# A change to a kernel

A Trainium2 kernel in raw Bass. Each change is traced through the code before it is run; then its result is given, and at the end why.

## The inputs

From the reference program:

~~~python
kernel_name = 'mk_adj_resnorm_d1_adj_128_269211'
_drawn_inputs = setup_inputs
def setup_inputs(seed: int = 0):
    np.random.seed(seed)
    _w = jnp.asarray
    def _rec_inputs():
        import jax
        import jax.numpy as jnp
        _gk = jax.random.key(seed)
        x = -9.806e-05 + 1 * jax.random.normal(jax.random.fold_in(_gk, 1), (8192, 128), jnp.float32)
        _a = jax.random.bernoulli(jax.random.fold_in(_gk, 2), 0.00390625, (8192, 8192))
        _a = jnp.logical_or(_a, jnp.eye(8192, dtype=bool))
        _af = _a.astype(jnp.float32)
        _af = _af * jax.random.uniform(jax.random.fold_in(_gk, 3), (8192, 8192), jnp.float32, 0.05, 1)
        adj = _af
        return x, adj
    x, adj = _rec_inputs()
    def _L0_gnn_setup():
        import jax, jax.numpy as jnp
        import numpy as np
        def _lap_mul(A, x):
            d = 1.0 / jnp.sqrt(jnp.sum(A, axis=-1))
            return d[:, None] * (A @ (d[:, None] * x))
        key = jax.random.key(seed)
        k1, k2, k3, k4, k5, k6 = jax.random.split(key, 6)
        N, D_IN, D_OUT = (4096, 128, 128)
        x = jax.random.normal(k1, (N, D_IN), dtype=jnp.float32)
        A = jax.random.uniform(k2, (N, N), dtype=jnp.float32)
        s1 = 1.0 / np.sqrt(D_IN)
        W1 = jax.random.uniform(k3, (D_IN, D_OUT), minval=-s1, maxval=s1, dtype=jnp.float32)
        b1 = jax.random.uniform(k4, (D_OUT,), minval=-s1, maxval=s1, dtype=jnp.float32)
        W2 = jax.random.uniform(k5, (D_IN, D_OUT), minval=-s1, maxval=s1, dtype=jnp.float32)
        b2 = jax.random.uniform(k6, (D_OUT,), minval=-s1, maxval=s1, dtype=jnp.float32)
        return {'x': x, 'A': A, 'W1': W1, 'b1': b1, 'W2': W2, 'b2': b2, 'sigma': 1, 'k': 4}
    _L0_gnn_all = _L0_gnn_setup()
    _L0_gnn_in = {k: v for k, v in _L0_gnn_all.items() if k in ('W1', 'b1', 'W2', 'b2', )}
    del _L0_gnn_all
    return {
        "x": x,
        "adj": adj,
        "L0_gnn_W1": _L0_gnn_in["W1"],
        "L0_gnn_b1": _L0_gnn_in["b1"],
        "L0_gnn_W2": _L0_gnn_in["W2"],
        "L0_gnn_b2": _L0_gnn_in["b2"],
    }
def setup_inputs(seed=0):
    import zlib
    import numpy as np
    out = dict(_drawn_inputs(seed))
    spreads = {}
    factors = {}
    for name, (base, spread) in spreads.items():
        noise = np.random.default_rng([zlib.crc32(name.encode()), seed]).standard_normal(out[name].shape)
        drawn = base * np.exp(spread * noise) if base else spread * noise
        out[name] = jnp.asarray(drawn.astype(out[name].dtype))
    for name, factor in factors.items():
        out[name] = (out[name] * factor).astype(out[name].dtype)
    return out
~~~

## The kernel

This version passes the check below. Parts that the changes do not touch are left out, as marked.

~~~python
import itertools
import numpy as np
import concourse.bass as bass
from concourse import mybir
from contextlib import ExitStack
F32 = mybir.dt.float32
F32R = mybir.dt.float32r
U32 = mybir.dt.uint32
ALU = mybir.AluOpType
ACT = mybir.ActivationFunctionType
AX = mybir.AxisListType.X
N, D, P = 8192, 128, 128
T = N // P
# ... lines 14 to 16 left out
KNN, TOP = 4, 8
GT = 8
G = T // GT
# ... lines 20 to 34 left out
LAST = (G - 1) * GT // TB
# ... lines 36 to 42 left out
LN_EPS, D2_EPS, SLOPE = 1e-5, 1e-10, 0.1
# ... lines 44 to 85 left out
def build(nc, x, at, W1, b1, W2, b2, consts, out, xs_dram, xh_dram, xl_dram, acc_dram):
# ... lines 87 to 102 left out
    def next_slot(n, may):
        def free_at(k):
            if now[k] is None:
# ... lines 106 to 124 left out
    with ctx:
        top_of = {"next": -(-nc.sbuf_base // 64) * 64}
        def sb(name, shape, dt=F32, at=None):
            if at is None:
# ... lines 129 to 132 left out
        def sem(name):
            return ctx.enter_context(nc.semaphore(name))
# ... lines 135 to 149 left out
        rowsum = sb("rowsum", [P, T])
        dsc = sb("dsc", [P, T])
        sq = sb("sq", [P, T])
        d2s = sb("d2s", [P, T])
        sval_t = sb("sval_t", [P, T * KNN])
        tiny = sb("tiny", [P, 5, GT])
        xs = R1[:, 0:N].rearrange("p (t d) -> p t d", d=D)
        cache = sb("cache", [P, SLOTS_A - SLOTS_2, TB, BC], at=top_of["zh"])
        slots_a = [ring[:, k] for k in range(SLOTS_B)]
        slots_a += [R1[:, N + k * SLOT:N + (k + 1) * SLOT].rearrange("p (k c) -> p k c", c=BC) for k in range(2)]
        slots_a += [cache[:, k] for k in range(SLOTS_A - SLOTS_2)]
        slots_a += [R1[:, k * SLOT:(k + 1) * SLOT].rearrange("p (k c) -> p k c", c=BC) for k in (2, 3)]
        slots_a += [R2[:, b * BC:b * BC + SLOT].rearrange("p (k c) -> p k c", c=BC) for b in SLOTS_Y.values()]
        total = R1[:, N + 2 * SLOT:N + 3 * SLOT]
        tmp = R1[:, 2 * N - SLOT:2 * N]
        half = tmp[:, 0:2 * BC]
        part = tmp[:, 3 * BC:4 * BC]
        e_raw = tmp[:, 0:SQH * P]
        y = tmp[:, 0:BC]
        zn = tmp[:, BC:2 * BC].rearrange("p (j d) -> p j d", j=TB)
        window = tmp[:, 2 * BC:2 * BC + WIN]
        junk = tmp[:, 2 * BC + 256:2 * BC + 256 + P]
        z2 = tmp[:, 3 * BC:4 * BC]
        score = [R1[:, 0:N], R1[:, N:2 * N]]
        raw = [ring[:, :].rearrange("p s k c -> p (s k c)")[:, i * PIECE:(i + 1) * PIECE]
               .rearrange("p (k c) -> p k c", k=PT) for i in range(RAW)]
        over = top_of["ring"] + RAW * PIECE * 4
        ah = sb("ah", [P, SPLIT, PT, BC], F32R, at=over)
        al = sb("al", [P, SPLIT, PT, BC], F32R, at=over + SPLIT * PIECE * 4)
        xgh = sb("xgh", [P, GT, D], F32R, at=over + 2 * SPLIT * PIECE * 4)
        acc = R2[:, 0:HB * BC]
        sq_row = R2[:, 0:NE // 2 * EC]
        at_ = [HB * BC]
        def cut(n):
            at_[0] += n
            return R2[:, at_[0] - n:at_[0]]
        xg = cut(GT * D).rearrange("p (j d) -> p j d", j=GT)
# ... lines 187 to 192 stand in the diff
        sidx = cut(T * KNN).bitcast(U32).rearrange("p (t m) -> p t m", t=T)
        assert at_[0] + GT * D <= N
        xgl = sb("xgl", [P, GT, D], F32R, at=top_of["R2"] + 4 * at_[0])
        xsh = sb("xsh", [P, T, D], F32R, at=top_of["zh"])
        xsl = sb("xsl", [P, T, D], F32R, at=top_of["zl"])
        over1 = top_of["R1"] + 4 * N
        ah_2 = [sb(f"ah_2{k}", [P, TB, BC], F32R, at=over1 + k * SLOT * 4) for k in range(2)]
        al_2 = [sb(f"al_2{k}", [P, TB, BC], F32R, at=top_of["R1"] + k * SLOT * 4) for k in range(2)]
        x_last = sb("x_last", [P, 2, 2, TB, D], F32R, at=over1 + 2 * SLOT * 4)
        def half_of_xs(part, q):
            if q >= B - 2:
                return x_last[:, q - (B - 2), part]
            return (xsh, xsl)[part][:, q * TB:(q + 1) * TB]
        spare = R2[:, (B - 1) * BC:B * BC]
        raw_t = [R1[:, k * SLOT:(k + 1) * SLOT].rearrange("p (k c) -> p k c", c=BC) for k in range(3)]
        for name, where in (("raw_sq", top_of["sqn"]), ("raw_z", top_of["zl"] + 3 * SLOT * 4),
                            ("raw_ring", top_of["ring"] + 3 * SLOT * 4)):
            raw_t.append(sb(name, [P, TB, BC], at=where)[:, :, :])
        def low_tile(t):
            return xsl[:, t] if t < (G - 2) * GT else xsh[:, t + GT]
        ah_t = [sb(f"ah_t{k}", [P, TB, BC], F32R, at=top_of["ring"] + k * SLOT * 4) for k in range(2)]
        al_t = [sb("al_t0", [P, TB, BC], F32R, at=top_of["ring"] + 2 * SLOT * 4),
                sb("al_t1", [P, TB, BC], F32R, at=top_of["R1"] + 3 * SLOT * 4)]
        bt = [N]
        def cut1(n):
            bt[0] += n
            return R1[:, bt[0] - n:bt[0]]
        gx = [cut1(TB * KNN * D).rearrange("p (j m d) -> p j m d", j=TB, m=KNN) for _ in range(2)]
        gs = [cut1(BC).rearrange("p (j d) -> p j d", j=TB) for _ in range(2)]
        yf = [cut1(BC) for _ in range(2)]
        xb = [cut1(BC).rearrange("p (j d) -> p j d", j=TB) for _ in range(2)]
# ... lines 224 to 260 left out
        dve = sem("dve")
        dve3 = sem("dve3")
        dve4 = sem("dve4")
        act1 = sem("act1")
        st_ok = sem("st_ok")
        gram = sem("gram")
        copied = sem("copied")
        placed = sem("placed")
        dist_ok = sem("dist_ok")
        near_ok = sem("near_ok")
        act3 = sem("act3")
        r2_ok = sem("r2_ok")
        root2_ok = sem("root2_ok")
        s_xn = sem("s_xn")
        xg_ok = sem("xg_ok")
        s_xg = sem("s_xg")
        s_xg_last = sem("s_xg_last")
        sq_rows = sem("sq_rows")
        sq_row_ok = sem("sq_row_ok")
        seeded = sem("seeded")
        s_acc = sem("s_acc")
        s_acc_in = sem("s_acc_in")
        ld_b = [sem(f"ld_b{s}") for s in range(RAW)]
        prodb = sem("prodb")
        flushed = sem("flushed")
        s_split = sem("s_split")
        s_xs = [sem(f"s_xs{k}") for k in range(2)]
        ld_t = [sem(f"ld_t{k}") for k in range(RAW_T)]
        rounded = sem("rounded")
        rest = sem("rest")
# ... lines 291 to 296 stand in the diff
        al_dve = sem("al_dve")
        prod_t = sem("prod_t")
        light_ok = sem("light_ok")
        s_gx = [sem(f"s_gx{k}") for k in range(2)]
        wt_ok = sem("wt_ok")
        gs_ok = sem("gs_ok")
        u_ok = sem("u_ok")
        yf_light = sem("yf_light")
        yf_heavy = sem("yf_heavy")
        v_ok = sem("v_ok")
        s_xb = [sem(f"s_xb{k}") for k in range(2)]
        var_ok = sem("var_ok")
        std_ok = sem("std_ok")
        out_ok = sem("out_ok")
        s_out = [sem(f"s_out{k}") for k in range(2)]
        block = ctx.enter_context(nc.Block())
        class Link:
            def __init__(self, eng, own, base):
                self.eng, self.own, self.base, self.n = eng, own, base, 0
            def __call__(self, ins):
                self.n += 1
                ins.then_inc(self.own, 1)
                self.eng.wait_ge(self.own, self.base + self.n)
        def hold(eng):
# ... lines 321 to 332 stand in the diff
        last_quad = {}
        def free_of_stage_1(eng, k):
            m = last_in[k]
            eng.wait_ge(rows_added, (B - 1) * (m // B) + max(m % B, 1))
            if one[m] in prod_at:
# ... lines 338 to 344 stand in the diff
            return isinstance(n, int) and n == 0
        n_light = [sum(b in LIGHTS for b in FIN[:f + 1]) for f in range(B)]
        n_heavy = [f + 1 - n_light[f] for f in range(B)]
        plain = [h >= LAST for b, h in tail]
        halved = [u for u in range(len(tail)) if not plain[u]]
        place_of = {u: n for n, u in enumerate(halved)}
        def wait_rest(eng, u):
            if place_of[u] < BY_POOL:
                eng.wait_ge(al_pool, place_of[u] + 1)
            else:
                eng.wait_ge(al_dve, place_of[u] - BY_POOL + 1)
        def wait_halves_free(eng, u):
            if place_of[u] >= 2:
                eng.wait_ge(prod_t, halved[place_of[u] - 2] + 1)
        def wait_yf(eng, f):
            if FIN[f] in LIGHTS:
                eng.wait_ge(yf_light, n_light[f])
            else:
                eng.wait_ge(yf_heavy, n_heavy[f])
        LATE, GAP, NP = 2, 4, HB * PIECES
        early, late = (HB - LATE) * PIECES, LATE * PIECES
        turn = [[[] for _ in range(NE)] for _ in range(GT)]
        for k in range(late):
            at_k = (2 * k + 1) * NE // late
            turn[at_k // NE][at_k % NE].append((2, early + k))
        for k in range(early):
            at_k = 2 * NE + GAP + ((k + 1) * ((GT - 2) * NE - GAP) - 1) // early
            turn[at_k // NE][at_k % NE].append((1, k))
        turn_last = [[[bk for bk in cell if bk[0] == 2] for cell in row] for row in turn]
        for k in range(NP):
            at_k = 2 * NE + GAP + ((k + 1) * ((GT - 2) * NE - GAP) - 1) // NP
            turn_last[at_k // NE][at_k % NE].append((1, k))
        def is_last(g):
            return isinstance(g, int) and g == G - 1
        def pieces_at(g, j, c):
            table = turn_last if isinstance(g, int) and g == G - 1 else turn
            return [(back, k) for back, k in table[j][c] if not isinstance(g, int) or g >= back]
        def has_next(g, back, k):
            return not (isinstance(g, int) and g == G - 1 and back == 1 and k == NP - 1)
        @block.sync
        def _(sp):
# ... lines 386 to 393 left out
            for n, (b, q) in enumerate(one + two):
                m = before_of[n]
                if m is not None and m >= n_one:
                    sp.wait_ge(al_ok, m - n_one + 1)
                elif m is None and SLOTS_A <= slot_of[n] < SLOTS_A + SLOTS_X:
                    sp.wait_ge(prod1, len(flat))
                    sp.wait_ge(xl_ok, len(halves))
                elif m is not None:
# ... lines 402 to 405 left out
                if n < n_one and n % B == B // 2:
                    tiles = slice(n // B * TB, (n // B + 1) * TB)
                    sp.dma_start(xs[:, tiles], x[:, tiles]).then_inc(s_x[n // B], 16)
# ... lines 409 to 411 left out
            def group_loads(g, first):
                for k in range(NP):
                    ib, p = k // PIECES, k % PIECES
                    if not first or k >= RAW:
                        sp.wait_ge(rest, g * NP + (k - RAW + 1))
                    half = p % (TB // PT) * PT
                    src = at[ib, bass.ds(g * (GT // TB) + p // (TB // PT), 1), :, half:half + PT, :]
                    sp.dma_start(raw[k % RAW], src.rearrange("o p k c -> p (o k) c")).then_inc(ld_b[k % RAW], 16)
                    if k == RAW - 1:
                        sp.wait_ge(xg_ok, g + 1)
                        dst = xs_dram[bass.ds(g * GT * P, GT * P)]
                        sp.dma_start(dst.rearrange("(t p) d -> p t d", p=P), xg).then_inc(s_xg, 16)
                        dst = xh_dram[bass.ds(g, 1)].rearrange("o p t d -> p (o t) d")
                        sp.dma_start(dst, xgh[:, :, :].bitcast(F32)).then_inc(s_split, 16)
                        dst = xl_dram[bass.ds(g, 1)].rearrange("o p t d -> p (o t) d")
                        sp.dma_start(dst, xgl[:, :, :].bitcast(F32)).then_inc(s_split, 16)
                        sp.wait_ge(s_xg, 16 * (g + 1))
                        sp.dma_start(xg, x[:, bass.ds((g + 1) * GT, GT)]).then_inc(s_xn, 16)
            group_loads(0, True)
            with sp.Fori(1, G - 1) as g:
# ... lines 432 to 439 left out
            def load_xs(g):
                low = g if g < G - 2 else G - 1
                sp.dma_start(xsh[:, g * GT:(g + 1) * GT].bitcast(F32), xh_dram[g]).then_inc(s_xs[g >= 2], 16)
                dst = (xsl if g < G - 2 else xsh)[:, low * GT:(low + 1) * GT].bitcast(F32)
                sp.dma_start(dst, xl_dram[g]).then_inc(s_xs[g >= 2], 16)
            sp.wait_ge(s_split, 32 * (G - 1))
            sp.wait_ge(placed, T - 1)
            for g in range(3):
                load_t(g)
                sp.wait_ge(gram, NE * (T - 1) + g + 1)
                load_xs(g)
            sp.wait_ge(gram, NE * T)
            load_t(3)
            load_t(4)
            for g in range(3, G - 1):
                load_xs(g)
            sp.wait_ge(prodb, NP * (G - 1))
            load_t(5)
            for u in range(RAW_T, len(tail)):
                load_t(u)
                if u == LAST - 2:
                    sp.wait_ge(s_acc, 16 * HB * (G - 1))
# ... lines 462 to 464 left out
        def _(pe):
            pe.wait_ge(const_ok, 1)
            started = [0] * B
            def product(b, q):
                n = load_at[b, q]
                first = started[b] == 0
# ... lines 471 to 473 left out
                if first and b >= YB:
                    pe.wait_ge(y_saved, b - YB + 1)
                for k in range(TB):
                    i = pe.matmul(PS[:, b % YB], xs[:, q * TB + k], slots_a[slot_of[n]][:, k],
                                  start=first and k == 0, stop=prod_at[b, q] == closed[b] and k == TB - 1)
# ... lines 479 to 540 left out
            def scores(g, j, c, first):
# ... lines 542 to 544 left out
                if first and j == 0 and c % (NE // 2) == 0:
                    pe.wait_ge(sqn_ok, 1 + c // (NE // 2))
                if first and j == 0:
                    pe.wait_ge(z2_ok, min(B, 2 * c + 4))
                    pe.wait_ge(zl_ok, min(B, 2 * c + 4))
                on_seed = is_seeded(first, j, c)
                if on_seed:
                    pe.wait_ge(seeded, NE // 2 * (GT * g + j) + c // 2 + 1 - NE // 2)
                elif not (first and j == 0 and c < 2):
# ... lines 554 to 574 left out
            def piece(g, k):
# ... lines 576 to 579 left out
                if p == 0:
                    if not (isinstance(g, int) and g == 0 and ib < 3):
                        pe.wait_ge(flushed, HB * g + ib - 2)
                    if ib == 0:
                        pe.wait_ge(xg_ok, g + 1)
# ... lines 585 to 598 left out
            def group_pe(g):
                for j in range(GT):
                    for c in range(NE):
                        scores(g, j, c, is_first(g))
                        if is_first(g) and (j, c) == (0, 0):
# ... lines 604 to 606 left out
                        if is_first(g) and (j, c) == (0, 1):
                            z_transposed(B - 1)
                            squares(B - 2)
                        if is_first(g) and (j, c) == (0, 2):
                            squares(B - 1)
                        if is_first(g) and (j, c) == (0, NE - 1):
# ... lines 613 to 619 left out
            with pe.Fori(3, G - 1) as g:
                group_pe(g)
            group_pe(G - 1)
            pe.wait_ge(copied, NE * T)
            pe.wait_ge(flushed, HB * (G - 1))
            def quad(u):
# ... lines 626 to 628 left out
                first, last = h == (LAST if light else 0), h == B - 1
                if first and light and b >= 2:
                    pe.wait_ge(light_ok, b - 1)
                if first and not light and b >= HB + 2:
                    pe.wait_ge(yf_heavy, b - HB - 1)
                if plain[u]:
                    pe.wait_ge(xg_ok, G)
                    pe.wait_ge(ld_t[u % RAW_T], 16 * (u // RAW_T + 1))
                    for k in range(TB):
                        i = pe.matmul(bank, xg[:, (h * TB + k) % GT], raw_t[u % RAW_T][:, k],
                                      start=first and k == 0, stop=last and k == TB - 1)
                    i.then_inc(prod_t, 1)
                    return
                pe.wait_ge(*((s_xs[0], 64) if h < 4 else (s_xs[1], 32 * (G - 3))))
                n = place_of[u]
                pe.wait_ge(rnd_t, n + 1)
                for k in range(TB):
                    t = h * TB + k
                    pe.matmul(bank, xsh[:, t], ah_t[n % 2][:, k], start=first and k == 0, stop=False)
# ... lines 648 to 679 left out
        def _(act):
# ... lines 681 to 688 left out
            for b in range(B):
# ... lines 690 to 693 left out
                act.activation(tiny[:, 0, 0:TB], rowsum[:, b * TB:(b + 1) * TB], ACT.Sqrt).then_inc(root_ok, 1)
                if b == B - 1:
                    high_half(B - 1)
                while saved < B and all(q <= b for r, q in flat if r == saved):
                    act.wait_ge(prod1, closed[saved])
                    for k, first in SLOTS_Y.items():
                        if first == saved:
# ... lines 701 to 706 left out
            def z_squares(pi):
                b = blocks2[pi]
                act.wait_ge(zn_ok, pi + 1)
                for j in range(TB):
                    if pi + j:
                        act.wait_ge(sq_ok, TB * pi + j)
                    act.activation(junk, zn[:, j], ACT.Square,
                                   accum_out=sq[:, b * TB + j:b * TB + j + 1]).then_inc(sq_ok, 1)
# ... lines 715 to 735 left out
            def s_of_distances(g):
                act.wait_ge(dist_ok, g + 1)
                act.activation(dist, dist, ACT.Sqrt).then_inc(act3, 1)
                act.wait_ge(act3, g + 1)
                act.activation(near, dist, ACT.Exp, scale=-0.5).then_inc(near_ok, 1)
            def root_of_sums(g):
                act.wait_ge(r2_ok, g + 1)
                act.activation(tiny[:, 1], tiny[:, 0], ACT.Sqrt).then_inc(root2_ok, 1)
# ... lines 744 to 758 left out
                act.activation(sq_row[:, i * EC:(i + 1) * EC],
                               PS[:, 2 * (i % 2):2 * (i % 2) + 2].rearrange("p b c -> p (b c)"),
                               ACT.Copy).then_inc(sq_row_ok, 1)
            def seed(i):
                act.activation(PS[:, 0:2].rearrange("p b c -> p (b c)"), sq_row[:, i * EC:(i + 1) * EC],
                               ACT.Copy).then_inc(seeded, 1)
            def group_act(g):
                first = isinstance(g, int) and g == 0
                for j in range(GT):
                    for c in range(NE):
                        if c == 0 and not (first and j < 2):
                            act.wait_ge(placed, GT * g + j - 1)
                        if c == 0 and first and j == 0:
                            act.wait_ge(prod2, len(two))
                            act.wait_ge(xl_ok, len(halves))
                        if c == 0 and first and j == 1:
                            act.wait_ge(sqs, B)
                        act.wait_ge(gram, NE * (GT * g + j) + c + 1)
                        act.activation(score[j % 2][:, c * EC:(c + 1) * EC],
                                       PS[:, 2 * (c % 2):2 * (c % 2) + 2].rearrange("p b c -> p (b c)"),
                                       ACT.Copy).then_inc(copied, 1)
                        if first and (j, c) == (0, NE - 1):
                            for i in range(NE // 2):
                                copy_squares(i)
                            act.wait_ge(sq_row_ok, NE // 2)
                            seed(0)
                        if c % 2 == 0 and not (first and j == 0) and (c < NE - 2 or not (is_last(g) and j == GT - 1)):
                            act.wait_ge(copied, NE * (GT * g + j) + c + 1)
                            seed((c // 2 + 1) % (NE // 2))
                        if first and (j, c) == (0, 0):
                            z_split(B - 2)
# ... lines 790 to 798 stand in the diff
                                round_piece(g - back, k + 1)
                            if k % PIECES == 0 and not (isinstance(g, int) and g == back and k == 0):
                                flush_unit(*((g - back, k // PIECES - 1) if k else (g - back - 1, HB - 1)))
            group_act(0)
            round_piece(0, 0)
            for g in (1, 2):
                group_act(g)
            with act.Fori(3, G - 1) as g:
                group_act(g)
            group_act(G - 1)
            flush_unit(G - 2, HB - 1)
            act.wait_ge(prodb, NP * (G - 1))
            def round_t(u):
                act.wait_ge(ld_t[u % RAW_T], 16 * (u // RAW_T + 1))
                wait_halves_free(act, u)
                act.activation(ah_t[place_of[u] % 2][:, :, :], raw_t[u % RAW_T], ACT.Copy).then_inc(rnd_t, 1)
            def load_xb(f):
                if f >= 2:
                    act.wait_ge(out_ok, f - 1)
                act.dma_start(xb[f % 2], x[:, FIN[f] * TB:(FIN[f] + 1) * TB]).then_inc(s_xb[f % 2], 16)
            def weigh(f, j):
                act.wait_ge(s_gx[f % 2], 16 * TB * KNN * (f // 2 + 1))
                t = FIN[f] * TB + j
                for m in range(KNN):
                    i = act.activation(gx[f % 2][:, j, m], gx[f % 2][:, j, m], ACT.Copy, scale=sval[:, t, m:m + 1])
                i.then_inc(wt_ok, 1)
            def heavy_y(f):
                act.wait_ge(u_ok, f + 1)
                if f >= 2:
                    act.wait_ge(v_ok, f - 1)
# ... lines 829 to 835 left out
            for u in range(len(tail)):
                if not plain[u]:
                    round_t(u)
                if u == BY_POOL:
                    s_of_distances(G - 1)
                if u == BY_POOL + 1:
                    root_of_sums(G - 1)
                    act.wait_ge(placed, T)
# ... lines 844 to 847 left out
                        weigh(f, u - FIN_AT[f] + 7)
                    if u == FIN_AT[f] + 1 and FIN[f] in HEAVIES:
                        heavy_y(f)
                    if u == FIN_AT[f] + 6:
                        root_var(f)
                    if u == FIN_AT[f] + 8:
                        store(f)
            heavy_y(B - 1)
            root_var(B - 1)
            store(B - 1)
            for k in range(2):
                act.wait_ge(s_out[k], 16 * B // 2)
        @block.gpsimd
        def _(pool):
            def stationary(g, j, first):
                if not (first and j < 2):
                    pool.wait_ge(gram, NE * (GT * g + j - 1))
                    hold(pool)
                t = (GT * g + j) * P
                pool.tensor_copy(zst[:, j % 2, 0], zh[:, bass.ds(t, P)]).then_inc(st_ok, 1)
                pool.tensor_copy(zst[:, j % 2, 1], zl[:, bass.ds(t, P)]).then_inc(st_ok, 1)
            def add_unit(g, ib):
                pool.wait_ge(flushed, HB * g + ib + 1)
                hold(pool)
                if is_first(g):
                    pool.dma_start(acc_dram[ib], flush).then_inc(s_acc, 16)
                else:
                    pool.dma_start(acc_dram[ib], flush, accum_op=ALU.add).then_inc(s_acc, 16)
            def rest_of_piece(g, k):
                n, k = NP * g + k, k % NP
# ... lines 878 to 883 stand in the diff
                pool.wait_ge(d2_ok, g + 1)
                hold(pool)
                pool.tensor_tensor(xg, xg, bcast(tiny[:, 4], D), ALU.mult).then_inc(xg_scaled, 1)
            def high_of_xg(g):
                if not is_first(g):
                    pool.wait_ge(prodb, NP * g)
                    hold(pool)
                    pool.wait_ge(s_split, 32 * g)
                    hold(pool)
                pool.wait_ge(xg_scaled, g + 1)
                hold(pool)
                pool.tensor_copy(xgh[:, :, :], xg).then_inc(xgh_ok, 1)
            def low_of_xg(g):
                pool.wait_ge(xgh_ok, g + 1)
                pool.tensor_tensor(xgl[:, :, :], xg, xgh[:, :, :].bitcast(F32), ALU.subtract).then_inc(xg_ok, 1)
            def group_pool(g):
                first = isinstance(g, int) and g == 0
                for j in range(GT):
                    if j < GT - 1:
                        stationary(g, j + 1, first)
# ... lines 904 to 909 stand in the diff
                            high_of_xg(g - 1)
                        if not first and (j, c) == (2, 2):
                            low_of_xg(g - 1)
                        for back, k in pieces_at(g, j, c):
                            if has_next(g, back, k):
                                rest_of_piece(g - back, k + 1)
                            if k % PIECES == 0 and not (isinstance(g, int) and g == back and k == 0):
                                add_unit(*((g - back, k // PIECES - 1) if k else (g - back - 1, HB - 1)))
            pool.wait_ge(z2_ok, 2 + GT // TB)
            pool.wait_ge(zl_ok, 2 + GT // TB)
            stationary(0, 0, True)
            group_pool(0)
            rest_of_piece(0, 0)
            for g in (1, 2):
                group_pool(g)
            with pool.Fori(3, G - 1) as g:
                group_pool(g)
            group_pool(G - 1)
            add_unit(G - 2, HB - 1)
            for u in range(BY_POOL):
                pool.wait_ge(rnd_t, u + 1)
                pool.tensor_tensor(al_t[u % 2][:, :, :], raw_t[u % RAW_T], ah_t[u % 2][:, :, :].bitcast(F32),
                                   ALU.subtract).then_inc(al_pool, 1)
            pool.wait_ge(xg_ok, G)
            dst = xs_dram[(G - 1) * GT * P:G * GT * P]
            pool.dma_start(dst.rearrange("(t p) d -> p t d", p=P), xg).then_inc(s_xg_last, 16)
            pool.wait_ge(idx_ok, G)
            pool.wait_ge(s_xg, 16 * (G - 1))
            pool.wait_ge(s_xg_last, 16)
            for f in range(B):
                if f >= 2:
                    pool.wait_ge(gs_ok, f - 1)
                for j in range(TB):
                    for m in range(KNN):
                        pool.indirect_dma_start(
                            gx[f % 2][:, j, m], None, xs_dram,
                            bass.IndirectOffsetOnAxis(ap=sidx[:, FIN[f] * TB + j, m:m + 1], axis=0))\
                            .then_inc(s_gx[f % 2], 16)
        @block.vector
        def _(v):
            link = Link(v, dve, 0)
            v.memset(ones[:, :], 1.0).then_inc(dve, 1)
            link.n += 1
            v.wait_ge(s_const, 16 * 8)
            link(v.tensor_copy(sel[:, :, :].rearrange("p k m -> p (k m)"), e_raw))
            v.sem_inc(const_ok, 1)
            def add_quad(b, i):
# ... lines 957 to 963 left out
                v.tensor_tensor(total.rearrange("p (k c) -> p k c", c=BC), other, slots_a[slot_of[n]], ALU.add)\
                 .then_inc(rows_added, 1)
            def add_tiles(b):
                v.wait_ge(rows_added, (B - 1) * (b + 1))
                link(v.tensor_tensor(half, total[:, 0:2 * BC], total[:, 2 * BC:4 * BC], ALU.add))
                v.tensor_tensor(part, half[:, 0:BC], half[:, BC:2 * BC], ALU.add).then_inc(part_ok, 1)
            def read_sums(b):
                v.wait_ge(summed, b + 1)
                v.tensor_copy(rowsum[:, b * TB:(b + 1) * TB], PS[:, YB, 0:TB]).then_inc(sums_read, 1)
            def scale_xs(b):
# ... lines 974 to 976 left out
                newton(link, rowsum[:, cols], tiny[:, 0, 0:TB], tiny[:, 1, 0:TB], tiny[:, 2, 0:TB], dsc[:, cols])
                v.wait_ge(s_x[b], 16)
                v.tensor_tensor(xs[:, cols], xs[:, cols], bcast(dsc[:, cols], D), ALU.mult).then_inc(xs_ok, 1)
# ... lines 980 to 998 left out
            def make_y(pi):
# ... lines 1000 to 1006 left out
                else:
                    v.wait_ge(prod2, last_quad[b])
                    v.tensor_tensor(y, cols, PS[:, 2 + pi % 2], ALU.add).then_inc(y_ok, 1)
            def make_z(pi):
# ... lines 1011 to 1015 left out
                for j in range(TB):
                    t = b * TB + j
                    i = v.scalar_tensor_tensor(zn[:, j], PS[:, 4, j * P:(j + 1) * P], dsc[:, t:t + 1], b1r[:, :],
                                               ALU.mult, ALU.add)
                link(i)
                v.scalar_tensor_tensor(zn, zn, SLOPE, zn, ALU.mult, ALU.max).then_inc(zn_ok, 1)
            def make_zl(pi):
                b = blocks2[pi]
                cols = slice(b * BC, (b + 1) * BC)
                v.wait_ge(z2_ok, pi + 1)
                v.tensor_tensor(zl[:, cols], PS[:, 5], zh[:, cols].bitcast(F32), ALU.subtract).then_inc(zl_ok, 1)
            def rest_2(n):
                v.wait_ge(rnd_2, n + 1)
                if n < 2:
                    v.wait_ge(prod1, len(flat))
                else:
                    v.wait_ge(prod2, n - 1)
                v.tensor_tensor(al_2[n % 2][:, :, :], slots_a[slot_of[n_one + n]], ah_2[n % 2][:, :, :].bitcast(F32),
                                ALU.subtract).then_inc(al_ok, 1)
            def squares_split(h):
                v.wait_ge(sqs, SQH + 2 if h == 0 else B)
                link(v.tensor_copy(sqn[:, h], PS[:, 6 + h]))
                link(v.tensor_tensor(spare, PS[:, 6 + h], sqn[:, h].bitcast(F32), ALU.subtract))
                link(v.tensor_scalar(spare, spare, masks[:, 1:2], None, ALU.mult))
                link(v.scalar_tensor_tensor(sqn[:, h], sqn[:, h].bitcast(F32), masks[:, 0:1], spare, ALU.mult, ALU.add))
                v.sem_inc(sqn_ok, 1)
            for n in range(len(two)):
                rest_2(n)
                for pi in range(B):
                    if n == min(ends[pi] + 1, len(two) - 1):
                        make_y(pi)
                        if pi >= 1:
                            make_z(pi - 1)
                        if pi >= 2:
                            make_zl(pi - 2)
                        if blocks2[pi] == B - 5:
                            squares_split(0)
            make_z(B - 1)
# ... lines 1054 to 1117 stand in the diff
                group_dve(g)
            lt = Link(v, dve4, 0)
            def rest_t(u):
                n = place_of[u]
                v.wait_ge(rnd_t, n + 1)
                wait_halves_free(v, u)
                for k in range(TB):
                    i = v.tensor_tensor(al_t[n % 2][:, k], raw_t[u % RAW_T][:, k], ah_t[n % 2][:, k].bitcast(F32),
                                        ALU.subtract)
                i.then_inc(al_dve, 1)
            def light_sum(b):
                v.wait_ge(prod_t, tail.index((b, B - 1)) + 1)
                v.wait_ge(s_acc_in, 16)
                cols = acc[:, b * BC:(b + 1) * BC]
                v.tensor_tensor(cols, cols, PS[:, 2 + b % 2], ALU.add).then_inc(light_ok, 1)
            def neighbours(f):
                v.wait_ge(wt_ok, TB * (f + 1))
                lt(v.tensor_tensor(gx[f % 2][:, :, 0:2], gx[f % 2][:, :, 0:2], gx[f % 2][:, :, 2:4], ALU.add))
                if f >= 2:
                    v.wait_ge(u_ok, f - 1)
                v.tensor_tensor(gs[f % 2], gx[f % 2][:, :, 0], gx[f % 2][:, :, 1], ALU.add).then_inc(gs_ok, 1)
            def light_y(f):
                v.wait_ge(u_ok, f + 1)
                v.wait_ge(light_ok, FIN[f] + 1)
                if f >= 2:
                    v.wait_ge(v_ok, f - 1)
                v.tensor_tensor(yf[f % 2], PS[:, 4 + f % 2], acc[:, FIN[f] * BC:(FIN[f] + 1) * BC], ALU.add)\
                 .then_inc(yf_light, 1)
            def add_bias(f):
                v.wait_ge(s_xb[f % 2], 16 * (f // 2 + 1))
                lt(v.tensor_tensor(xb[f % 2], xb[f % 2], b2r[:, :].unsqueeze(1).to_broadcast([P, TB, D]), ALU.add))
            def residual(f):
                v.wait_ge(v_ok, f + 1)
                for j in range(TB):
                    t = FIN[f] * TB + j
                    i = v.scalar_tensor_tensor(xb[f % 2][:, j], PS[:, 6 + f % 2, j * P:(j + 1) * P], d2s[:, t:t + 1],
                                               xb[f % 2][:, j], ALU.mult, ALU.add)
                lt(i)
            def moments(f):
                for j in range(TB):
                    i = v.bn_stats(stats[f % 2][:, j], xb[f % 2][:, j])
                lt(i)
                for j in range(TB):
                    i = v.bn_aggr(mv[f % 2][:, j], stats[f % 2][:, j])
                lt(i)
                v.tensor_scalar(mv[f % 2][:, :, 1], mv[f % 2][:, :, 1], LN_EPS, None, ALU.add).then_inc(var_ok, 1)
            def normalize(f):
                v.wait_ge(std_ok, f + 1)
                lt(v.reciprocal(rstd[f % 2], rstd[f % 2]))
                if f >= 2:
                    v.wait_ge(s_out[f % 2], 16 * (f // 2))
                for j in range(TB):
# ... lines 1170 to 1182 stand in the diff
                for b in LIGHTS:
                    if u == tail.index((b, B - 1)) + 2:
                        light_sum(b)
                for f in range(B):
                    if u == FIN_AT[f] - 3:
                        neighbours(f)
                    if u == FIN_AT[f] + 1 and FIN[f] in LIGHTS:
                        light_y(f)
                    if u == FIN_AT[f] + 2:
                        add_bias(f)
                    if u == FIN_AT[f] + 4:
                        residual(f)
                    if u == FIN_AT[f] + 5:
                        moments(f)
                    if u == FIN_AT[f] + 6:
                        normalize(f)
            add_bias(B - 1)
            residual(B - 1)
            moments(B - 1)
            normalize(B - 1)
def kernel(x, adj, L0_gnn_W1, L0_gnn_b1, L0_gnn_W2, L0_gnn_b2):
    import concourse.bacc as bacc
    from concourse.bass_utils import run_bass_kernel_spmd
    adj = np.asarray(adj)
    at = np.ascontiguousarray(adj.reshape(B, BC, T // TB, TB, P).transpose(0, 2, 4, 3, 1))
    arrays = {
        "x": np.ascontiguousarray(np.asarray(x).reshape(T, P, D).transpose(1, 0, 2)), "at": at,
        "W1": np.ascontiguousarray(L0_gnn_W1), "b1": np.ascontiguousarray(L0_gnn_b1),
        "W2": np.ascontiguousarray(L0_gnn_W2), "b2": np.ascontiguousarray(L0_gnn_b2),
        "consts": constants(),
    }
    nc = bacc.Bacc("TRN2", target_bir_lowering=False, num_devices=1)
    ins = {k: nc.dram_tensor(k, a.shape, F32, kind="ExternalInput").ap() for k, a in arrays.items()}
    out = nc.dram_tensor("out", (P, T, D), F32, kind="ExternalOutput").ap()
    xs_dram = nc.dram_tensor("xs_dram", (N, D), F32, kind="Internal").ap()
    xh_dram, xl_dram = (nc.dram_tensor(n, (G, P, GT, D), F32, kind="Internal").ap() for n in ("xh_dram", "xl_dram"))
# ... lines 1219 to 1221 left out
    return np.ascontiguousarray(r.results[0]["out"].reshape(P, T, D).transpose(1, 0, 2)).reshape(N, D)
~~~

## The check

Each version is built for the chip and then run in the instruction-level simulator with its race detector on. The run must end, and the outputs must be finite and agree with the reference within bounds. A version can fail by a data race, a semaphore race, a deadlock, NaN or inf, wrong values, a read of memory that it has not written, or a refusal by the build. The simulator fills memory that was never written with NaN and refuses most reads of bytes that still belong to an earlier tile. The race detector takes semaphore waits and drains, with what follows from them, as order. Queue order serves between TensorE's matmuls and transposes, except in the row-tile case below; on another engine it does not order a compute instruction's write after an earlier compute instruction's read, whatever the distance. It also counts as data races, when nothing orders them, two engines on one PSUM bank and 32-partition quadrant, reads included; two matmuls from different row tiles of one tiling mode into one bank and quadrant; and two Pool instructions in which different Q7 cores both read or both write the same 16 partitions, the cores being counted from each operand's start partition. A wait on an engine's compute instruction covers its earlier compute instructions. Most reads of SBUF or PSUM bytes last written under another tensor's name are refused, padding included.

## Change 1, to the kernel above

~~~diff
--- before.py
+++ after.py
@@ -187,6 +187,7 @@
         flush = cut(BC)
         top = cut(GT * TOP).rearrange("p (j m) -> p j m", j=GT)
         place = cut(GT * TOP).bitcast(U32).rearrange("p (j m) -> p j m", j=GT)
+        pairs = cut(GT * 2).rearrange("p (j m) -> p j m", j=GT)
         dist = cut(GT * KNN).rearrange("p (j m) -> p j m", j=GT)
         near = cut(GT * KNN).rearrange("p (j m) -> p j m", j=GT)
         sval = sval_t[:, :].rearrange("p (t m) -> p t m", t=T)
@@ -291,6 +292,8 @@
         idx_ok = sem("idx_ok")
         xgh_ok = sem("xgh_ok")
         d2_ok = sem("d2_ok")
+        pool3 = sem("pool3")
+        taken = sem("taken")
         xg_scaled = sem("xg_scaled")
         rnd_t = sem("rnd_t")
         al_pool = sem("al_pool")
@@ -321,12 +324,12 @@
             eng.sem_inc(gate, 1)
         def bcast(ap, n):
             return ap.unsqueeze(len(ap.shape)).to_broadcast(list(ap.shape) + [n])
-        def newton(link, r, root, y0, a, y1):
-            link(nc.vector.reciprocal(y0, root))
-            link(nc.vector.tensor_tensor(a, y0, y0, ALU.mult))
-            link(nc.vector.tensor_tensor(a, a, r, ALU.mult))
-            link(nc.vector.tensor_scalar(a, a, -0.5, 1.5, ALU.mult, ALU.add))
-            link(nc.vector.tensor_tensor(y1, y0, a, ALU.mult))
+        def newton(link, r, root, y0, a, y1, eng=nc.vector):
+            link(eng.reciprocal(y0, root) if eng is nc.vector else eng.tensor_tensor(y0, root, r, ALU.divide))
+            link(eng.tensor_tensor(a, y0, y0, ALU.mult))
+            link(eng.tensor_tensor(a, a, r, ALU.mult))
+            link(eng.tensor_scalar(a, a, -0.5, 1.5, ALU.mult, ALU.add))
+            link(eng.tensor_tensor(y1, y0, a, ALU.mult))
         blocks2 = list(ORDER_2)
         ends = list(itertools.accumulate(sum(r == b for r, q in two) for b in blocks2))
         halves = range(1, B)
@@ -338,7 +341,7 @@
                 eng.wait_ge(prod1, prod_at[one[m]])
         for n, (b, q) in enumerate(two):
             last_quad[b] = n + 1
-        CHA, CHN, CHB = 2, 2, 8
+        CHAIN = 10
         def is_seeded(first, j, c):
             return c % 2 == 0 and not (first and j == 0)
         def is_first(n):
@@ -790,9 +793,9 @@
                             z_squares(B - 1)
                         if first and (j, c) == (0, 1):
                             z_split(B - 1)
-                        if not first and (j, c) == (1, 0):
+                        if not first and (j, c) == (1, 2):
                             s_of_distances(g - 1)
-                        if not first and (j, c) == (1, 4):
+                        if not first and (j, c) == (1, 5):
                             root_of_sums(g - 1)
                         for back, k in pieces_at(g, j, c):
                             if has_next(g, back, k):
@@ -878,6 +881,48 @@
                 pool.wait_ge(rounded, n + 1)
                 pool.tensor_tensor(al[:, k % SPLIT], raw[k % RAW], ah[:, k % SPLIT].bitcast(F32), ALU.subtract)\
                     .then_inc(rest, 1)
+            def take_first(g):
+                if not is_first(g):
+                    pool.wait_ge(near_ok, g)
+                    hold(pool)
+                pool.wait_ge(placed, GT * g + 1)
+                hold(pool)
+                pool.tensor_scalar(dist[:, 0:1], top[:, 0:1, 0:KNN], -2.0, None, ALU.mult)
+                pool.tensor_copy(sidx[:, bass.ds(g * GT, 1)], place[:, 0:1, 0:KNN]).then_inc(taken, 1)
+            def take_others(g):
+                lk = Link(pool, pool3, CHAIN * g)
+                pool.wait_ge(taken, g + 1)
+                hold(pool)
+                pool.wait_ge(placed, GT * (g + 1))
+                hold(pool)
+                lk(pool.tensor_scalar(dist[:, 1:GT], top[:, 1:GT, 0:KNN], -2.0, None, ALU.mult))
+                hold(pool)
+                lk(pool.tensor_tensor(dist, dist, bcast(sq[:, bass.ds(g * GT, GT)], KNN), ALU.add))
+                hold(pool)
+                pool.tensor_scalar(dist, dist, 0.0, D2_EPS, ALU.max, ALU.add).then_inc(dist_ok, 1)
+                pool.tensor_copy(sidx[:, bass.ds(g * GT + 1, GT - 1)], place[:, 1:GT, 0:KNN]).then_inc(idx_ok, 1)
+            def near_sums(g):
+                lk = Link(pool, pool3, CHAIN * g + 2)
+                tiles = bass.ds(g * GT, GT)
+                pool.wait_ge(near_ok, g + 1)
+                hold(pool)
+                lk(pool.tensor_tensor(pairs, near[:, :, 0:2], near[:, :, 2:4], ALU.add))
+                hold(pool)
+                lk(pool.tensor_tensor(tiny[:, 2], pairs[:, :, 0], pairs[:, :, 1], ALU.add))
+                hold(pool)
+                pool.tensor_tensor(tiny[:, 0], tiny[:, 2], rowsum[:, tiles], ALU.add).then_inc(r2_ok, 1)
+                pool.tensor_copy(sval[:, tiles], near)
+                pool.wait_ge(r2_ok, g + 1)
+                hold(pool)
+            def scale_of_rows(g):
+                lk = Link(pool, pool3, CHAIN * g + 4)
+                pool.wait_ge(root2_ok, g + 1)
+                hold(pool)
+                newton(lk, tiny[:, 0], tiny[:, 1], tiny[:, 3], tiny[:, 2], tiny[:, 4], pool)
+                hold(pool)
+                lk(pool.tensor_copy(d2s[:, bass.ds(g * GT, GT)], tiny[:, 4]))
+                assert 4 + lk.n == CHAIN
+                pool.sem_inc(d2_ok, 1)
             def scale_xg(g):
                 pool.wait_ge(s_xn, 16 * (g + 1))
                 hold(pool)
@@ -904,6 +949,14 @@
                     elif not (isinstance(g, int) and g == G - 1):
                         stationary(g + 1, 0, False)
                     for c in range(NE):
+                        if not first and (j, c) == (1, 1):
+                            take_others(g - 1)
+                        if not first and (j, c) == (1, 4):
+                            near_sums(g - 1)
+                        if not first and (j, c) == (1, 7):
+                            scale_of_rows(g - 1)
+                        if (j, c) == (3, 0) and not is_last(g):
+                            take_first(g)
                         if not first and (j, c) == (2, 0):
                             scale_xg(g - 1)
                         if not first and (j, c) == (2, 1):
@@ -1054,64 +1107,40 @@
             make_zl(B - 2)
             make_zl(B - 1)
             squares_split(1)
-            K3 = GT + CHA + CHB
-            def base3(g):
-                return K3 * g - (0 if is_first(g) else CHA + CHB)
             def find(g, j):
-                before = 0 if is_first(g) else CHA if j == 0 else CHA + CHB
-                between = 0 if is_first(g) or j else CHN
                 v.wait_ge(copied, NE * (GT * g + j + 1))
                 hold(v)
+                if not is_first(g) and j < 2:
+                    v.wait_ge((taken, idx_ok)[j], g)
+                    hold(v)
                 v.max(top[:, j], score[j % 2]).then_inc(dve3, 1)
-                v.wait_ge(dve3, base3(g) + before + j + 1)
+                v.wait_ge(dve3, GT * g + j + 1)
                 hold(v)
-                if between:
-                    near_sums(g - 1, Link(v, dve3, base3(g) + CHA + 1))
-                    hold(v)
                 v.max_index(place[:, j], top[:, j], score[j % 2]).then_inc(placed, 1)
-            def chain_a(g):
-                lk = Link(v, dve3, base3(g + 1))
-                v.wait_ge(placed, GT * (g + 1))
+            def last_chain_a(lk):
+                g = G - 1
+                v.wait_ge(xg_ok, g)
+                v.wait_ge(placed, T)
                 lk(v.tensor_scalar(dist, top[:, :, 0:KNN], -2.0, None, ALU.mult))
-                lk(v.tensor_tensor(dist, dist, bcast(sq[:, bass.ds(g * GT, GT)], KNN), ALU.add))
-                assert lk.n == CHA
+                lk(v.tensor_tensor(dist, dist, bcast(sq[:, g * GT:T], KNN), ALU.add))
                 v.tensor_scalar(dist, dist, 0.0, D2_EPS, ALU.max, ALU.add).then_inc(dist_ok, 1)
-                hold(v)
-                v.tensor_copy(sidx[:, bass.ds(g * GT, GT)], place[:, :, 0:KNN]).then_inc(idx_ok, 1)
-                v.wait_ge(idx_ok, g + 1)
-                hold(v)
-            def chain_b(g, behind):
-                lk = Link(v, dve3, base3(g + 1) + CHA + behind + CHN)
-                scale_of_rows(g, lk)
-                v.sem_inc(d2_ok, 1)
-                assert lk.n == CHB - CHN
-            def near_sums(g, lk):
-                tiles = bass.ds(g * GT, GT)
-                v.wait_ge(near_ok, g + 1)
+                v.tensor_copy(sidx[:, g * GT:T], place[:, :, 0:KNN]).then_inc(idx_ok, 1)
+            def last_near_sums(lk):
+                g = G - 1
+                v.wait_ge(near_ok, G)
                 lk(v.tensor_reduce(tiny[:, 2], near, AX, ALU.add))
-                v.tensor_tensor(tiny[:, 0], tiny[:, 2], rowsum[:, tiles], ALU.add).then_inc(r2_ok, 1)
-                v.wait_ge(r2_ok, g + 1)
-                hold(v)
-                lk(v.tensor_copy(sval[:, tiles], near))
-            def scale_of_rows(g, lk):
-                tiles, d2g = bass.ds(g * GT, GT), tiny[:, 4]
-                v.wait_ge(root2_ok, g + 1)
-                if not is_first(g):
-                    hold(v)
-                    v.wait_ge(xg_ok, g)
-                newton(lk, tiny[:, 0], tiny[:, 1], tiny[:, 3], tiny[:, 2], d2g)
-                hold(v)
-                lk(v.tensor_copy(d2s[:, tiles], d2g))
+                v.tensor_tensor(tiny[:, 0], tiny[:, 2], rowsum[:, g * GT:T], ALU.add).then_inc(r2_ok, 1)
+                v.wait_ge(r2_ok, G)
+                lk(v.tensor_copy(sval[:, g * GT:T], near))
+            def last_scale_of_rows(lk):
+                v.wait_ge(root2_ok, G)
+                newton(lk, tiny[:, 0], tiny[:, 1], tiny[:, 3], tiny[:, 2], tiny[:, 4])
+                lk(v.tensor_copy(d2s[:, (G - 1) * GT:T], tiny[:, 4]))
             def scale_last_xg(g):
                 v.wait_ge(s_xn, 16 * (g + 1))
                 v.tensor_tensor(xg, xg, bcast(tiny[:, 4], D), ALU.mult).then_inc(xg_ok, 1)
             def group_dve(g):
-                if not is_first(g):
-                    chain_a(g - 1)
-                find(g, 0)
-                if not is_first(g):
-                    chain_b(g - 1, 1)
-                for j in range(1, GT):
+                for j in range(GT):
                     find(g, j)
             group_dve(0)
             with v.Fori(1, G) as g:
@@ -1170,13 +1199,13 @@
                     i = v.tensor_scalar(res[f % 2][:, j], xb[f % 2][:, j], mv[f % 2][:, j, 0:1],
                                         rstd[f % 2][:, j:j + 1], ALU.subtract, ALU.mult)
                 i.then_inc(out_ok, 1)
-            chain_a(G - 1)
-            lk = Link(v, dve3, base3(G) + CHA)
+            lk = Link(v, dve3, T)
+            last_chain_a(lk)
             for u in range(BY_POOL, len(tail)):
                 if u == BY_POOL + 1:
-                    near_sums(G - 1, lk)
+                    last_near_sums(lk)
                 if u == BY_POOL + 2:
-                    scale_of_rows(G - 1, lk)
+                    last_scale_of_rows(lk)
                     scale_last_xg(G - 1)
                 if not plain[u]:
                     rest_t(u)
~~~

### Trace

1. The hunks in order.
 - `pairs`: 16 floats per partition, cut from R2 ahead of `dist`, `near`, `sidx` and `xgl`.
 - Semaphores `pool3` and `taken`.
 - `newton` gains `eng`; off the Vector engine it forms `y0` as `root / r`.
 - `CHA, CHN, CHB` become `CHAIN = 10`.
 - ACT: `s_of_distances` moves to (1,2), `root_of_sums` to (1,5).
 - Pool: new `take_first`, `take_others`, `near_sums`, `scale_of_rows`, touching `top`, `place`, `dist`, `sidx`, `near`, `pairs`, `tiny`, `sval`, `d2s`.
 - Pool calls: (1,1), (1,4), (1,7) for group g-1; (3,0) for g unless last.
 - DVE: `find` waits on `taken` or `idx_ok`; chains stay only for the last group.
 - Tail: Link base T, calls renamed.

2. Space. With P=128, T=64, GT=8, and BC=512 taken from one bank, the cuts after `acc` are 1024+512+64+64+16+32+32+256 = 2000 columns. Adding 1024 for `xgl` gives 3024, against 8192. The assert then needs HB·512 ≤ 5168; before it was ≤ 5184. No multiple of 512 lies between, so an assert that held still holds. The shift is 64 bytes, so alignment survives.

3. `CHAIN`. `take_others` links 2 (base 10g), `near_sums` 2 (base 10g+2), and `scale_of_rows` 5 in `newton` plus one copy (base 10g+4). That makes 10, as asserted. For g=0 the values run 1..10; for g=6, 61..70. Only Pool increments `pool3`.

4. DVE counts. `find` uses `dve3` at `GT * g + j + 1`: 1..8 in group 0, up to 64 in group 7. The tail's `Link(v, dve3, T)` continues from 64. The removed base arithmetic has no remaining user in the printed code.

5. Can `find` overwrite `top` or `place` before Pool reads them? For j=0, `v.wait_ge((taken, idx_ok)[j], g)` needs `take_first(g-1)`, whose increment sits on the `sidx` copy after the `dist` read. For j=1 it needs `idx_ok` ≥ g, on the last instruction of `take_others(g-1)`; j=2..7 come behind that wait. At g=7 both need 7, and Pool calls for groups 0..6 give 7. DVE's own earlier `max_index` reads of `top[:, j]` are ordered too: Pool waited on `placed` GT·(g-1)+1 and GT·g before those increments. The slots are safe.

6. `dist`. `take_first(g)` writes column 0 after `near_ok` ≥ g, so ACT's Exp for g-1 has read it. `take_others` waits `taken` ≥ g+1 before combining, so column 0 is complete across Pool instructions. The two in-place steps each follow a `pool3` wait, and the last increments `dist_ok`. The Trainium skill's GPSIMD page warns that consecutive Pool instructions are no barrier between Q7 cores; here every dependent pair has a semaphore wait, and all operands start at partition 0.

7. `near` and `sval`. The `sval` copy reads `near` with no increment. Could ACT's next Exp overtake it? ACT first waits `dist_ok`, incremented by a later Pool instruction; a wait covers earlier ones. For group 7 the increment is DVE's, after `v.wait_ge(xg_ok, g)` with g=7, which is Pool's `low_of_xg(6)`, later than every Pool chain. Closed.

8. `tiny`. Pool writes row 0 in `near_sums(g)`; ACT's earlier read finished before `root2_ok`, which Pool waited on in `scale_of_rows(g-1)`. Row 2 is read by the row-0 sum, and the trailing `pool.wait_ge(r2_ok, g + 1)` precedes `newton` reusing it. ACT writes row 1 after `r2_ok`, later than Pool's divide of the previous group. Row 4 is read by the `d2s` copy, linked, and by `scale_xg`, whose `xg_scaled` is waited on in `high_of_xg`. `pairs` is written by a linked add before its linked read.

9. First reads. `sq` comes from ACT in stage 2 and group 0; Pool's `placed` wait rests on DVE's `copied` wait, which is on later ACT work. `rowsum` comes from DVE before any `find`. `sidx` and `dist` in R2 are now written during group 0 at (3,0); `placed` ≥ 1 puts that after DVE's stage-2 work. They remain views of R2.

10. Deadlock in a middle group, g=4. Pool at (1,1) has passed `stationary(4,2)`, needing tile 0's gram, then waits `placed` 32, which is `find(3,7)`. DVE is then at `find(4,1)`, waiting `idx_ok` 4 from that call. ACT needs `placed` 33 for tile 2 and 34 for tile 3, so it is free through tile 1. ACT at (1,2) waits `dist_ok` from Pool (1,1); Pool (1,4) waits `near_ok` from ACT (1,2); ACT (1,5) waits `r2_ok` from Pool (1,4); Pool (1,7) waits `root2_ok` from ACT (1,5). Each points to an earlier cell.

11. Piece work between those cells. `rest_of_piece` in a cell needs `rounded` from the same or an earlier ACT cell: Pool's (1,1)..(1,3) need ACT through (1,3), while ACT is held at (1,2) by Pool's `take_others` at (1,1), which comes before this piece work, and then at (1,5). PE's tile 1 uses a `zst` copied before these waits. `take_first(4)` at (3,0) needs `find(4,0)`, already required for tile 2. `low_of_xg` at (2,2) still precedes PE's first piece at (2,5). No cycle appears.

12. Shared semaphores. `dist_ok` and `r2_ok` take 1..7 from Pool and 8 from DVE after `xg_ok` ≥ 7. `idx_ok` takes 8 after DVE waited for 7. `xg_ok` 8 comes from `scale_last_xg`, behind the same wait. `d2_ok` is waited on only by Pool for groups 0..6. Increments cannot meet another's wait.

13. Last group. DVE writes `dist`, `tiny`, `sval` and `d2s` behind `xg_ok` 7, so Pool is finished with them. The links cover `tiny`, and `residual` reads `d2s` behind the same order. ACT's `weigh` waits for gathers that Pool issued after `xg_ok` 8, so `sval` is complete. `pool.wait_ge(idx_ok, G)` orders all `sidx` writes before the gathers.

14. Values and legality. `sqrt(r)/r` equals `1/sqrt(r)`, and the Newton step then refines it. Pool touches no PSUM. Should `eng is nc.vector` be false in stage 1, the quotient is still right. Whether Pool takes `ALU.divide` in `tensor_tensor`, the Trainium skill does not say; nothing printed forbids it, so a residual doubt stays there. Pool already uses `hold`.

15. Weighing. No fault was found. The riskiest new access is `find(g,1)` overwriting `top` and `place` while Pool is copying the previous group; `v.wait_ge((taken, idx_ok)[j], g)` closes it. The remaining doubt is a refusal of the Pool divide. The forecast is a pass.

Verdict before the run: it passes the check (chance of passing: 80 in 100).

### Result

The version was refused by the build.

~~~text
AssertionError: tensor_tensor on nc.gpsimd: divide with in0 dt.float32, in1 dt.float32 and out dt.float32 has no Pool-engine datapath: with a floating-point out the Pool engine runs only pow, or add, subtract and mult on floating-point inputs (neuron-cc: NCC_IBIR766 "the Pool engine only supports pow/add/subtract/mult for float TensorTensor", or NCC_IXCG966 / NCC_IXCG083 when in0 is a 32- or 64-bit integer); use nc.vector.tensor_tensor
  line 977, in _: group_pool(g)
  line 957, in group_pool: scale_of_rows(g - 1)
  line 921, in scale_of_rows: newton(lk, tiny[:, 0], tiny[:, 1], tiny[:, 3], tiny[:, 2], tiny[:, 4], pool)
  line 328, in newton: link(eng.reciprocal(y0, root) if eng is nc.vector else eng.tensor_tensor(y0, root, r, ALU.divide))
~~~

## Trying a fix

The build refuses `eng.tensor_tensor(y0, root, r, ALU.divide)`: for floating-point output Pool's `tensor_tensor` runs only pow, add, subtract and mult. Step 14 left this open as a doubt. Change 1 passes `pool` from `scale_of_rows` into `newton`, whose new non-Vector branch forms the start value by dividing. No other printed Pool `tensor_tensor` divides. A repair can supply 1/root on Pool with an operation the message allows, and keep the `pool3` count in step with `CHAIN`. Raising `root` to a tensor of -1 does so; row 2 (`a`) is free to hold the exponent until the next step overwrites it. That adds one linked instruction: 2 + 2 + 6 + 1 = 11, so `CHAIN` must be 11. Returning the chain to Vector would undo the change.

~~~diff
--- before.py
+++ after.py
@@ -326,5 +326,9 @@
             return ap.unsqueeze(len(ap.shape)).to_broadcast(list(ap.shape) + [n])
         def newton(link, r, root, y0, a, y1, eng=nc.vector):
-            link(eng.reciprocal(y0, root) if eng is nc.vector else eng.tensor_tensor(y0, root, r, ALU.divide))
+            if eng is nc.vector:
+                link(eng.reciprocal(y0, root))
+            else:
+                link(eng.tensor_scalar(a, root, 0.0, -1.0, ALU.mult, ALU.add))
+                link(eng.tensor_tensor(y0, root, a, ALU.pow))
             link(eng.tensor_tensor(a, y0, y0, ALU.mult))
             link(eng.tensor_tensor(a, a, r, ALU.mult))
@@ -342,5 +346,5 @@
         for n, (b, q) in enumerate(two):
             last_quad[b] = n + 1
-        CHAIN = 10
+        CHAIN = 11
         def is_seeded(first, j, c):
             return c % 2 == 0 and not (first and j == 0)
~~~

The quotient is gone, and the message itself lists pow for a floating-point `tensor_tensor`. The exponent is complete before the power reads it, and the power is complete before `a` is overwritten, because each is linked. With `CHAIN` 11 the bases of successive groups meet exactly. New risks are the enum name `ALU.pow` and the simulator's handling of it; a race or stall hidden behind the refusal also remains possible. A pass is more likely than not. Chance of passing: 75 in 100.

The patched version passed the check.

The run confirms that the build accepts Pool's pow and that the version passes with `CHAIN` at 11; the patched version was not run on a chip. The patch cures the fault for the check, because the refused divide is gone. It costs one more linked Pool instruction per group; a tile of -1 filled once before the groups could serve instead. Neither edit was run alone.

## Why change 1 failed

The rule comes from the builder's message: an ALU operation that one engine accepts may have no datapath on another, and Pool's floating-point `tensor_tensor` takes a short list in which divide is missing. Before the change these lines were protected because `newton` ran on Vector throughout and formed its first estimate with `nc.vector.reciprocal`.

On a chip. The build refuses this version, so no program exists and nothing reaches a chip.

The trace in hindsight. Step 14 reached the deciding expression and asked "Whether Pool takes `ALU.divide` in `tensor_tensor`", but with "nothing printed forbids it" left only "a residual doubt". Absence of a printed ban is not a permission. Step 15 is where the verdict goes wrong: it named `find(g,1)` as the riskiest new access, repeated the doubt about the divide and still forecast a pass. Step 14's remark that the quotient is right concerns the arithmetic, which the refusal never lets run.

The printed code held a warning. The change keeps `reciprocal` for Vector and writes a special branch for Pool, while Pool's printed `tensor_tensor` calls before the change use `ALU.subtract` and `ALU.mult`. The divide was a new operation on that engine in the printed code.

The counts in steps 3 and 4 (10 links per group, 64 on `dve3` before the tail) recount correctly for the failing version, but they do not bear on the refusal. The patched version has 11 links per group.

To carry over. When a change puts elementwise work on Pool, whether moved from Vector or new, check the ALU operation of every `tensor_tensor` against what Pool runs: by this message, with a floating-point out, only pow, or add, subtract and mult on floating-point inputs, with divide refused.
